# A change to a kernel

A Trainium2 kernel in raw Bass for eight cores. Each change is traced through the code before it is run; then its result is given, and at the end why.

## The inputs

From the reference program:

~~~python
kernel_name = 'mk_decoder_preln_d4_seqx_r8_9e159d'
~~~

The reference program's inputs, by name, type and shape, before any split over the cores:

~~~text
x: float32 [8, 256, 128]
ctx_1024: float32 [8, 64, 128]
mask_1xSxS2_if1: int32 [1, 256, 64]
L0_attn_Wq: float32 [128, 128]
L0_attn_Wk: float32 [128, 128]
L0_attn_Wv: float32 [128, 128]
L0_attn_Wo: float32 [128, 128]
L0_attn_norm_w: float32 [16]
L0_xattn_Wq: float32 [128, 128]
L0_xattn_bq: float32 [128]
L0_xattn_Wk: float32 [128, 128]
L0_xattn_bk: float32 [128]
L0_xattn_Wv: float32 [128, 128]
L0_xattn_bv: float32 [128]
L0_xattn_Wo: float32 [128, 128]
L0_xattn_bo: float32 [128]
L0_ffn_weight: float32 [128, 128]
L0_ffn_bias: float32 [128]
L1_attn_W_kv: float32 [128, 32]
L1_attn_g_kv: float32 [32]
L1_attn_W_kdec: float32 [32, 128]
L1_attn_W_vdec: float32 [32, 128]
L1_attn_W_q: float32 [128, 64]
L1_attn_W_qdec: float32 [64, 128]
L1_attn_W_krope: float32 [128, 512]
L1_attn_W_qrope: float32 [64, 512]
L1_attn_W_o: float32 [128, 128]
L1_ffn_centroids: float32 [16, 128]
L1_ffn_expert_biases: float32 [16]
L1_ffn_Wr: float32 [16, 128, 128]
L1_ffn_br: float32 [16, 128]
L1_ffn_Ws: float32 [2, 128, 128]
L1_ffn_bs: float32 [2, 128]
L2_attn_q_proj_weight: float32 [128, 128]
L2_attn_k_proj_weight: float32 [128, 128]
L2_attn_v_proj_weight: float32 [128, 128]
L2_attn_o_proj_weight: float32 [128, 128]
L2_xattn_Wq: float32 [128, 128]
L2_xattn_bq: float32 [128]
L2_xattn_Wk: float32 [128, 128]
L2_xattn_bk: float32 [128]
L2_xattn_Wv: float32 [128, 128]
L2_xattn_bv: float32 [128]
L2_xattn_Wo: float32 [128, 128]
L2_xattn_bo: float32 [128]
L2_ffn_router_w: float32 [64, 128]
L2_ffn_e_bias: float32 [64]
L2_ffn_gate_w: float32 [64, 128, 64]
L2_ffn_up_w: float32 [64, 128, 64]
L2_ffn_down_w: float32 [64, 64, 128]
L2_ffn_sh_gate_w: float32 [128, 256]
L2_ffn_sh_up_w: float32 [128, 256]
L2_ffn_sh_down_w: float32 [256, 128]
L3_attn_wq: float32 [128, 128]
L3_attn_wk: float32 [128, 128]
L3_attn_wv: float32 [128, 128]
L3_attn_wo: float32 [128, 128]
L3_attn_norm1_w: float32 [128]
L3_attn_norm2_w: float32 [128]
L3_attn_w1: float32 [512, 128]
L3_attn_w2: float32 [128, 512]
L3_attn_w3: float32 [512, 128]
L3_xattn_Wq: float32 [128, 128]
L3_xattn_bq: float32 [128]
L3_xattn_Aq: float32 [16, 128]
L3_xattn_Bq: float32 [128, 16]
L3_xattn_Wf: float32 [256, 128]
L3_xattn_bf: float32 [256]
L3_xattn_Af: float32 [16, 128]
L3_xattn_Bf: float32 [256, 16]
L3_xattn_Wp: float32 [128, 128]
L3_xattn_bp: float32 [128]
L3_xattn_Ap: float32 [16, 128]
L3_xattn_Bp: float32 [128, 16]
L3_ffn_Wr: float32 [8, 128]
L3_ffn_W1: float32 [8, 512, 128]
L3_ffn_b1: float32 [8, 512]
L3_ffn_W2: float32 [8, 128, 512]
L3_ffn_b2: float32 [8, 128]
~~~

## The kernel

This version passes the check below. Parts that the changes do not touch are left out, as marked.

~~~python
from contextlib import ExitStack, contextmanager
import numpy as np
import concourse.bass as bass
from concourse import mybir
F32 = mybir.dt.float32
F32R = mybir.dt.float32r
BF16 = mybir.dt.bfloat16
I32 = mybir.dt.int32
ALU = mybir.AluOpType
ACT = mybir.ActivationFunctionType
X = mybir.AxisListType.X
ds = bass.ds
P = 128
ALL = 8
# ... lines 15 to 17 left out
ALL_TILES = ALL * T
# ... lines 19 to 125 left out
def linear_attention_and_cross(nc, net):
    H, D, G = 8, 16, 2
    J = H // G
    DUO, FIRST = 2, 4
    E1 = D + 1
    w, wx, w8 = net.weights["L0_attn"], net.weights["L0_xattn"], net.weights["L0_ffn"]["W"]
    CROSS, TT, PREPARE = ALL // DUO, DUO * T, ALL
# ... lines 133 to 136 left out
    with layer(nc, net, "l0a") as (sem, sb):
# ... lines 138 to 152 left out
        x_kT, x_vT, key_map = sb("x_kT", [P, ALL * C]), sb("x_vT", [P, ALL * C]), sb("key_map", [P, ALL * C])
        key_bias, masked_bias, row_keep = sb("key_bias", [P, ALL * C]), sb("masked_bias", [P, ALL, T, C]), sb("row_keep", [P, CROSS, TT, C])
        values = sb("values", [C, ALL, P])
# ... lines 156 to 173 left out
        kv_psum, kq_psum, kv_ready, kq_ready = sem("kv_psum"), sem("kq_psum"), sem("kv_ready"), sem("kq_ready")
# ... lines 175 to 179 left out
        V_READS, KQ_READS = 3, 3
# ... lines 181 to 186 left out
        kv_ps, w_ps = ps[:, 7, 0:3 * P], ps[:, 6, 0:3 * P]
        amax_ps = ps[:, 5, 0:P]
        ctx_ps, x_k_ps, x_v_ps, map_ps, bias_ps, values_ps = ps[:, 0, :], ps[:, 1, :], ps[:, 2, :], ps[:, 3, :], ps[:, 0, :], ps[0:C, 1:3, :]
        def x_hT_ps(c):
            return ps[:, 6 + c % 2, :]
        def x_s_ps(c):
            return ps[:, (0, 3)[c % 2], 0:TT * C]
        def x_pT_ps(c):
            return ps[0:C, 1 + c % 2, :]
        def x_y_ps(c):
            return ps[:, 4 + c % 2, :]
        with nc.Block(no_gpsimd_drain=True) as block:
            @block.gpsimd
            def _(pool):
                pool.memset(net.zeros_bf[:], 0.0).then_inc(zeroed, 1)
                pool.memset(v1[:], 0.0).then_inc(cleared, 1)
                pool.memset(state[:], 0.0).then_inc(cleared, 1)
                pool.wait_ge(cleared, 2)
                def counts(b):
                    pool.wait_ge(scaled, 1 if T * (b + 1) <= FIRST else 2)
                    if b > 1:
                        pool.wait_ge(o_psum, b - 1)
                    pool.tensor_copy(v1[:, b % 2, :, :, D:E1], net.rstd[:, b * T:(b + 1) * T].unsqueeze(2).unsqueeze(3).to_broadcast([P, T, H, 1])).then_inc(counted, 1)
                for b in range(2):
                    counts(b)
                for b in range(ALL):
                    duo = b // DUO
                    rows = slice(b % DUO * T * H, (b % DUO + 1) * T * H)
                    pool.wait_ge(raw_ready, b + 1)
                    if duo > 1:
                        pool.wait_ge(rms_step, rms_steps * (duo - 1))
                    pool.tensor_tensor(sq[:, duo % 2, rows], raw[:, duo % 2, rows], raw[:, duo % 2, rows], ALU.mult).then_inc(squared, 1)
                    if b + 2 < ALL:
                        counts(b + 2)
                    if b == 2:
                        make_constants(pool, net, made)
                    if b % DUO == DUO - 1:
                        pool.wait_ge(rms_step, rms_steps * (duo + 1))
                        pool.wait_ge(onT_psum, duo)
                        pool.tensor_tensor(on[:], raw[:, duo % 2, :, 0:D], rms[:].unsqueeze(2).to_broadcast([P, ROWS, D]), ALU.mult).then_inc(on_ready, 1)
                both = [m[:].unsqueeze(1).to_broadcast([P, DUO, T, C]) for m in (keep, penalty)]
                pool.wait_ge(mask_ready, 2)
                pool.wait_ge(map_ready, 2)
                for c in range(CROSS):
                    own = slice(DUO * c, DUO * (c + 1))
                    bias = key_bias[:, DUO * c * C:DUO * (c + 1) * C].rearrange("p (j c) -> p j c", j=DUO).unsqueeze(2).to_broadcast([P, DUO, T, C])
                    pool.tensor_tensor(masked_bias[:, own], bias, both[0], ALU.mult).then_inc(bias_step, 1)
                    pool.wait_ge(bias_step, c + 1)
                    pool.tensor_tensor(masked_bias[:, own], masked_bias[:, own], both[1], ALU.add).then_inc(masked_ready, 1)
                    pool.wait_ge(x_norm_step, norm_steps(EARLY) + (norm_steps(TT) if c == CROSS - 1 else 0))
                    scale = net.rstd[:, c * TT:(c + 1) * TT].rearrange("p (j t) -> p j t", j=DUO).unsqueeze(3).to_broadcast([P, DUO, T, C])
                    pool.tensor_tensor(row_keep[:, c].rearrange("p (j t) c -> p j t c", j=DUO), scale, both[0], ALU.mult).then_inc(keep_ready, 1)
                pool.wait_ge(ctx_ready, 1)
                for j in range(2):
                    pool.tensor_copy(net.ctxT2[:, :, j * C:(j + 1) * C], net.ctxT[:, 0:B * C].rearrange("p (b c) -> p b c", c=C)).then_inc(doubled, 1)
                for c in range(CROSS):
                    pool.wait_ge(x_tail_step, 3 * TT * (c + 1))
                    if c > 1:
                        pool.wait_ge(ends_ready, c - 1)
                    tiles = slice(c * TT, (c + 1) * TT)
                    pool.tensor_tensor(x_centred[:, c % 2], net.x[:, tiles, :], net.mean[:, tiles].unsqueeze(2).to_broadcast([P, TT, P]),
                                       ALU.subtract).then_inc(row_centred, 1)
                pool.wait_ge(doubled, 2)
            @block.tensor
            def _(pe):
                pe.wait_ge(zeroed, 1)
                keep_warm(pe, net, 14)
                pe.wait_ge(net.loaded["L0_attn"], 16)
                pe.wait_ge(centring_ready, 1)
                pe.matmul(w_ps[:, 0:2 * P], centring[:], w["Wkv"], start=True, stop=True)
                pe.matmul(w_ps[:, 2 * P:3 * P], centring[:], w["Wq"], start=True, stop=True).then_inc(w_psum, 1)
                w_k, w_kv, w_v, w_q = W[:, 0:P], W[:, 0:2 * P], W[:, P:2 * P], W[:, 2 * P:3 * P]
                def state_turn(b):
                    if b == 0:
                        pe.wait_ge(amax_ready, 1)
                        pe.transpose(amax_ps, amax[:].to_broadcast([P, P]), ident).then_inc(amax_psum, 1)
                    pe.wait_ge(counted, b + 1)
                    pe.wait_ge(kq_ready, KQ_READS * (b + 1))
                    pe.wait_ge(kv_ready, V_READS * (b + 1))
                    pe.matmul(state_ps.rearrange("p (h e) -> p h e", e=E1), k0[:, b % 2], v1[:, b % 2, 0, :, 0:E1],
                              start=True, stop=True).then_inc(state_psum, 1)
                def diagonal_turn(b):
                    pe.wait_ge(s_ready, T * b)
                    for t in range(T):
                        tokens = slice(t * P, (t + 1) * P)
                        for c in range(2):
                            for i in range(4):
# ... lines 274 to 279 stand in the diff
                    pe.wait_ge(oT_ready, b + 1)
                    pe.wait_ge(raw_ready, b)
                    if b > DUO:
                        pe.wait_ge(tail_step, tail_steps * ((b - 1) // DUO - 1) + 1)
                    for t in range(T):
                        for g in range(G):
                            last = pe.transpose(oTT_ps[:, (t * G + g) * P:(t * G + g + 1) * P],
                                                oT[:, g * S + t * P:g * S + (t + 1) * P], ident)
                    last.then_inc(oTT_psum, 1)
                def project_turn(b):
                    pe.wait_ge(w_ready, 1)
                    pe.wait_ge(net.loaded[f"xT{b * X_LOADS // ALL}"], 16)
                    pe.wait_ge(kv_ready, V_READS * b)
                    tokens = [slice((b * T + t) * P, (b * T + t + 1) * P) for t in range(T)]
                    both = slice(b * S, (b + 1) * S)
                    pe.matmul(kv_ps[:, 0:2 * P], net.xT[:, tokens[0]], w_kv, start=True, stop=True)
                    pe.matmul(kv_ps[:, 2 * P:3 * P], net.xT[:, tokens[1]], w_v, start=True, stop=True).then_inc(kv_psum, 1)
                    pe.wait_ge(state_ready, b)
                    pe.matmul(kq_ps[:, 0:S], w_k, net.xT[:, both], start=True, stop=True)
                    pe.matmul(kq_ps[:, S:2 * S], w_q, net.xT[:, both], start=True, stop=True).then_inc(kq_psum, 1)
                def output_turn(b):
                    def products(g, t):
                        for j in range(J):
                            last = pe.matmul(o_ps[32 * j:32 * j + 32, g * S + t * P:g * S + (t + 1) * P], v1[:, b % 2, t, g * J + j, :],
                                             sT[:, t, g * J + j, :], start=(t == 0), stop=(t == 0 or g == G - 1))
                        return last
                    pe.wait_ge(oT_ready, b)
                    pe.wait_ge(s_ready, T * b + 1)
                    for g in range(G):
                        products(g, 0)
                    pe.wait_ge(state_ready, b + 1)
                    for g in range(G):
                        pe.matmul(o_ps[:, g * S + P:(g + 1) * S], state[:, g * J:(g + 1) * J, :].rearrange("p j e -> p (j e)"), q[:, b % 2, P:S],
                                  start=(g == 0), stop=False)
                    pe.wait_ge(s_ready, T * b + 2)
                    for g in range(G):
                        last = products(g, 1)
                    last.then_inc(o_psum, 1)
                def columns_turn(b):
                    if b % DUO == DUO - 1:
                        duo = b // DUO
                        pe.wait_ge(on_ready, duo + 1)
                        pe.wait_ge(raw_ready, min(b + 2, ALL))
                        for t in range(DUO * T):
                            last = pe.transpose(onT_ps[:, t * P:(t + 1) * P], on[:, t * H:(t + 1) * H, :].rearrange("p h d -> p (h d)"), ident)
                        last.then_inc(onT_psum, 1)
                def final_turn(b):
                    if b % DUO == DUO - 1:
                        pe.wait_ge(wo_ready, 1)
                        pe.wait_ge(onT_ready, b // DUO + 1)
                        for t in range(DUO * T):
                            last = pe.matmul(y_ps[:, t * P:(t + 1) * P], onT[:, t * P:(t + 1) * P], Wo[:], start=True, stop=True)
                        last.then_inc(y_psum, 1)
                def context_turn(_):
                    pe.wait_ge(net.loaded["ctx"], 16)
                    pe.wait_ge(net.loaded["L0_xattn"], 16)
                    pe.wait_ge(s_ready, T * ALL)
                    for n in range(ALL * C // P):
                        last = pe.transpose(ctx_ps[:, n * P:(n + 1) * P], net.ctx[:, n, :], ident)
                    last.then_inc(ctx_psum, 1)
                    pe.wait_ge(ctx_ready, 1)
                    pe.matmul(x_k_ps, wx["Wk"], net.ctxT[:], start=True, stop=True).then_inc(x_kv_psum, 1)
                    pe.matmul(x_v_ps, wx["Wv"], net.ctxT[:], start=True, stop=True).then_inc(x_kv_psum, 1)
                def map_turn(_):
                    pe.wait_ge(x_k_ready, 1)
                    pe.wait_ge(q_centred, 3)
                    pe.matmul(map_ps, WqT[:], x_kT[:], start=True, stop=True).then_inc(map_psum, 1)
                    pe.matmul(bias_ps, wx["bq"].to_broadcast([P, P]), x_kT[:], start=True, stop=True).then_inc(map_psum, 1)
                def values_turn(_):
                    pe.wait_ge(x_v_ready, 1)
                    for b in range(ALL):
                        last = pe.matmul(values_ps[:, b // 4, (b % 4) * P:(b % 4 + 1) * P], x_vT[:, b * C:(b + 1) * C], wx["Wo"], start=True, stop=True)
                    last.then_inc(values_psum, 1)
                def x_input_turn(c):
                    pe.wait_ge(tail_step, tail_steps * c + 1)
                    if c > 1:
                        pe.wait_ge(x_hT_ready, c - 1)
                    if c == 0:
                        pe.wait_ge(state_ready, ALL)
                    if c == 1:
                        pe.wait_ge(kv_ready, V_READS * ALL)
                    for t in range(TT):
                        last = pe.transpose(x_hT_ps(c)[:, t * P:(t + 1) * P], net.x[:, c * TT + t, :], ident)
                    last.then_inc(x_hT_psum, 1)
                def x_score_turn(c):
                    pe.wait_ge(x_hT_ready, c + 1)
                    if c == 0:
                        pe.wait_ge(map_ready, 2)
                    if c > 1:
                        pe.wait_ge(x_s_step, 2 * (c - 2) + 1)
                    for t in range(TT):
                        own = slice((DUO * c + t // T) * C, (DUO * c + t // T + 1) * C)
                        last = pe.matmul(x_s_ps(c)[:, t * C:(t + 1) * C], x_hT[:, c % 2, t * P:(t + 1) * P], key_map[:, own], start=True, stop=True)
                    last.then_inc(x_s_psum, 1)
                def x_probs_turn(c):
                    pe.wait_ge(x_p_ready, TT * (c + 1))
                    if c == 0:
                        pe.wait_ge(values_ready, 1)
                    if c > 1:
                        pe.wait_ge(x_pT_ready, c - 1)
                    for t in range(TT):
                        last = pe.transpose(x_pT_ps(c)[:, t * P:(t + 1) * P], x_p[:, c % 2, t, :], ident)
                    last.then_inc(x_pT_psum, 1)
                def x_output_turn(c):
                    pe.wait_ge(x_pT_ready, c + 1)
                    if c == 0:
                        pe.wait_ge(oT_ready, ALL)
                    if c == 1:
                        pe.wait_ge(tail_step, tail_steps * CROSS)
                    if c > 1:
                        pe.wait_ge(x_tail_step, 3 * TT * (c - 2) + TT)
                    for t in range(TT):
# ... lines 392 to 398 stand in the diff
            @block.scalar
            def _(act):
                def rows_turn(b):
                    duo = b // DUO
                    act.wait_ge(oTT_psum, b + 1)
                    if duo > 1:
                        act.wait_ge(on_ready, duo - 1)
                    act.copy(raw[:, duo % 2, b % DUO * T * H:(b % DUO + 1) * T * H],
                             oTT_ps.rearrange("p (h e) -> p h e", e=32)[:, :, 0:E1]).then_inc(raw_ready, 1)
                def project_turn(b):
                    def values():
                        act.wait_ge(kv_psum, b + 1)
                        act.wait_ge(scaled, 1 if T * (b + 1) <= FIRST else 2)
                        for t in range(T):
                            n = b * T + t
                            act.activation(v1[:, b % 2, t, :, 0:D], kv_ps[:, (t + 1) * P:(t + 2) * P].rearrange("p (h d) -> p h d", h=H), ACT.Copy,
                                           scale=rstd_squared[:, n:n + 1]).then_inc(kv_ready, 1)
                        act.copy(k0[:, b % 2], kv_ps[:, 0:P]).then_inc(kv_ready, 1)
                    if b > 0:
                        values()
                    act.wait_ge(kq_psum, b + 1)
                    for c in range(2):
                        act.activation(kz[:, b % 2, c, :], kq_ps[:, 0:S], ACT.Copy, scale=w["of_side"][:, c:c + 1]).then_inc(kq_ready, 1)
                    act.copy(q[:, b % 2], kq_ps[:, S:2 * S]).then_inc(kq_ready, 1)
                    if b == 0:
                        values()
                def output_turn(b):
                    act.wait_ge(o_psum, b + 1)
                    act.copy(oT[:], o_ps).then_inc(oT_ready, 1)
                def columns_turn(b):
                    if b % DUO == DUO - 1:
                        act.wait_ge(onT_psum, b // DUO + 1)
                        act.copy(onT[:], onT_ps).then_inc(onT_ready, 1)
                act.wait_ge(w_psum, 1)
                act.copy(W[:], w_ps).then_inc(w_ready, 1)
                act.wait_ge(net.loaded["L0_attn"], 16)
                act.activation(Wo[:], w["Wo"], ACT.Copy, scale=w["norm_w"]).then_inc(wo_ready, 1)
                act.wait_ge(cleared, 2)
                def context_turn(_):
                    act.wait_ge(ctx_psum, 1)
                    act.copy(net.ctxT[:], ctx_ps).then_inc(ctx_ready, 1)
                    act.wait_ge(net.loaded["L0_xattn"], 16)
                    act.wait_ge(x_kv_psum, 1)
                    act.activation(x_kT[:], x_k_ps, ACT.Identity, bias=wx["bk"]).then_inc(x_k_ready, 1)
                    act.wait_ge(x_kv_psum, 2)
                    act.activation(x_vT[:], x_v_ps, ACT.Identity, bias=wx["bv"]).then_inc(x_v_ready, 1)
                def map_turn(_):
                    act.wait_ge(map_psum, 1)
                    act.mul(key_map[:], map_ps, x_scale).then_inc(map_ready, 1)
                    act.wait_ge(map_psum, 2)
                    act.mul(key_bias[:], bias_ps, x_scale).then_inc(map_ready, 1)
                def x_input_turn(c):
                    act.wait_ge(x_hT_psum, c + 1)
                    if c > 1:
                        act.wait_ge(x_s_psum, c - 1)
                    act.copy(x_hT[:, c % 2], x_hT_ps(c)).then_inc(x_hT_ready, 1)
                def x_score_turn(c):
                    act.wait_ge(max_ready, c + 1)
                    if c > 1:
                        act.wait_ge(x_pT_psum, c - 1)
                        act.wait_ge(inverted, c - 1)
                    for t in range(TT):
                        act.activation(x_p[:, c % 2, t, :], x_s[:, c % 2, t, :], ACT.Exp, bias=nmax[:, c % 2, t:t + 1],
                                       accum_out=total[:, c % 2, t:t + 1]).then_inc(x_p_ready, 1)
                def x_probs_turn(c):
                    act.wait_ge(x_pT_psum, c + 1)
                    if c > 1:
                        act.wait_ge(x_y_psum, c - 1)
                    act.copy(x_pT[:, c % 2], x_pT_ps(c)).then_inc(x_pT_ready, 1)
                in_turns(act, [(-PREPARE - 3, x_probs_turn, CROSS),
                               (-1, rows_turn, ALL), (-PREPARE, context_turn, 1), (1, project_turn, ALL),
                               (-PREPARE - 1, map_turn, 1), (-PREPARE - 1, x_input_turn, CROSS),
                               (-2, columns_turn, ALL), (0, output_turn, ALL),
                               (-PREPARE - 2, x_score_turn, CROSS)])
            @block.vector
            def _(dve):
                dve.wait_ge(net.loaded["ident"], 16)
                dve.tensor_scalar(centring[:], ident, -1.0 / P, None, ALU.add).then_inc(centring_ready, 1)
                def scales(some, before):
                    norm_scales(dve, net, norm_step, some, before)
                    dve.wait_ge(norm_step, before + norm_steps(some.stop - some.start))
                    dve.tensor_scalar(floor[:, some], net.norm_a[:, some], LN_EPS, None, ALU.mult).then_inc(moments, 1)
                    dve.tensor_tensor(rstd_squared[:, some], net.rstd[:, some], net.rstd[:, some], ALU.mult).then_inc(scaled, 1)
                def statistics(first, last):
                    for n in range(first, last):
                        if n % (ALL_TILES // X_LOADS) == 0:
                            dve.wait_ge(net.loaded[f"x{n * X_LOADS // ALL_TILES}"], 16)
                        dve.bn_stats(net.stats[:, n, :], net.x[:, n, :]).then_inc(moments, 1)
                statistics(0, FIRST)
                dve.wait_ge(moments, FIRST)
                scales(slice(0, FIRST), 0)
                dve.wait_ge(net.loaded["L0_ffn"], 16)
                dve.tensor_reduce(amax[:], w8, X, ALU.max, apply_absolute_value=True).then_inc(amax_ready, 1)
                quantising = Steps(dve, quant_step, 0, SCALE_STEPS + 1 + QUANT_STEPS)
                dve.wait_ge(net.loaded["L0_attn"], 16)
                dve.wait_ge(cleared, 2)
                def scales_turn(b):
                    if b == 0:
                        statistics(FIRST, ALL_TILES)
                        dve.wait_ge(moments, ALL_TILES + 1)
                        scales(slice(FIRST, ALL_TILES), norm_steps(FIRST))
                        dve.wait_ge(moments, ALL_TILES + 2)
                def quantise_turn(b):
                    if b == 0:
                        dve.wait_ge(amax_psum, 1)
                        quantising.done(dve.tensor_reduce(amax_all[:], amax_ps, X, ALU.max))
                    elif b == 3:
                        quantising.settle()
                        fp8_scale(quantising, amax_all[:], w_scale[:], net.w_inverse[:])
                        quantising.done(dve.tensor_scalar(w_scaled[:], w8, w_scale[:], None, ALU.mult))
                        quantising.settle()
                        quantise(quantising, w_scaled[:], w_power[:], net.w_quantised[:])
                        quantising.close()
                def state_turn(b):
                    dve.wait_ge(state_psum, b + 1)
                    dve.wait_ge(o_psum, b)
                    dve.tensor_tensor(state[:, :, 0:E1], state_ps.rearrange("p (h e) -> p h e", e=E1),
                                      w["of_head16"].unsqueeze(2).to_broadcast([P, H, E1]), ALU.mult).then_inc(state_ready, 1)
                def diagonal_turn(b):
                    dve.wait_ge(s_psum, b + 1)
# ... lines 519 to 524 stand in the diff
                    duo = b // DUO
                    own = Steps(dve, rms_step, duo, rms_steps)
                    dve.wait_ge(squared, DUO * (duo + 1))
                    dve.wait_ge(on_ready, duo)
                    own.done(dve.tensor_reduce(var[:], sq[:, duo % 2, :, 0:D], X, ALU.add))
                    lowest = floor[:, duo * DUO * T:(duo + 1) * DUO * T].unsqueeze(2).to_broadcast([P, DUO * T, H])
                    own.done(dve.scalar_tensor_tensor(den[:].rearrange("p (n h) -> p n h", h=H), sq[:, duo % 2, :, D].rearrange("p (n h) -> p n h", h=H),
                                                      LN_EPS, lowest, ALU.mult, ALU.max))
                    own.settle()
                    own.done(dve.scalar_tensor_tensor(var[:], var[:], 1.0 / D, den[:], ALU.mult, ALU.add))
                    own.settle()
                    inverse_root(own, var[:], rms[:], tmp[:])
                    own.close()
                def final_turn(b):
                    if b % DUO == DUO - 1:
                        duo = b // DUO
                        own = Steps(dve, tail_step, duo, tail_steps)
                        dve.wait_ge(y_psum, duo + 1)
                        residual(own, net, duo, y_ps.rearrange("p (t d) -> p t d", d=P), DUO * T)
                        own.close()
                def x_scales(some, before):
                    norm_scales(dve, net, x_norm_step, some, before)
                def early_scales_turn(_):
                    dve.wait_ge(counted, ALL)
                    dve.wait_ge(tail_step, tail_steps * (CROSS - 1))
                    x_scales(slice(0, EARLY), 0)
                def mask_turn(_):
                    dve.wait_ge(net.loaded["mask"], 16)
                    dve.tensor_scalar(keep[:], net.mask[:], 0, None, ALU.not_equal).then_inc(mask_ready, 1)
                    dve.wait_ge(mask_ready, 1)
                    dve.tensor_scalar(penalty[:], keep[:], -1.0, 1.0e9, ALU.add, ALU.mult).then_inc(mask_ready, 1)
                def centre_turn(_):
                    dve.wait_ge(net.loaded["L0_xattn"], 16)
                    dve.bn_stats(q_mean[:, 0:6], wx["WqT"]).then_inc(q_centred, 1)
                    dve.wait_ge(q_centred, 1)
                    dve.bn_aggr(q_mean[:, 6:8], q_mean[:, 0:6]).then_inc(q_centred, 1)
                    dve.wait_ge(q_centred, 2)
                    dve.tensor_scalar(WqT[:], wx["WqT"], q_mean[:, 6:7], None, ALU.subtract).then_inc(q_centred, 1)
                def late_scales_turn(_):
                    dve.wait_ge(tail_step, tail_steps * CROSS)
                    x_scales(slice(EARLY, ALL_TILES), norm_steps(EARLY))
                def values_turn(_):
                    dve.wait_ge(values_psum, 1)
                    dve.tensor_tensor(values[:], values_ps.rearrange("c a (b d) -> c (a b) d", d=P),
                                      wx["bo"][0:C].unsqueeze(1).to_broadcast([C, ALL, P]), ALU.add).then_inc(values_ready, 1)
                def x_score_turn(c):
                    own = Steps(dve, x_s_step, c, 2)
                    by_row = x_s[:, c % 2].rearrange("p t c -> p (t c)")
                    dve.wait_ge(x_s_psum, c + 1)
                    dve.wait_ge(keep_ready, c + 1)
                    if c > 1:
                        dve.wait_ge(x_p_ready, TT * (c - 1))
                    own.done(dve.tensor_tensor(by_row, x_s_ps(c), row_keep[:, c].rearrange("p t c -> p (t c)"), ALU.mult))
                    own.settle()
                    dve.wait_ge(masked_ready, c + 1)
                    own.done(dve.tensor_tensor(by_row, by_row, masked_bias[:, DUO * c:DUO * (c + 1)].rearrange("p b t c -> p (b t c)"), ALU.add))
                    own.settle()
                    own.close()
                    dve.tensor_reduce(nmax[:, c % 2], x_s[:, c % 2], X, ALU.max, negate=True).then_inc(max_ready, 1)
                def x_final_turn(c):
                    dve.wait_ge(x_p_ready, TT * (c + 1))
                    dve.reciprocal(x_rden[:], total[:, c % 2, :]).then_inc(inverted, 1)
                    dve.wait_ge(inverted, c + 1)
                    dve.wait_ge(x_y_psum, c + 1)
                    own = Steps(dve, x_tail_step, c, 3 * TT)
                    for t in range(TT):
                        rows = net.x[:, c * TT + t, :]
                        own.done(dve.scalar_tensor_tensor(rows, x_y_ps(c)[:, t * P:(t + 1) * P], x_rden[:, t:t + 1], rows, ALU.mult, ALU.add))
                    for t in range(TT):
                        dve.wait_ge(x_tail_step, own.turn * own.per_turn + t + 1)
                        own.done(dve.bn_stats(net.stats[:, c * TT + t, :], net.x[:, c * TT + t, :]))
                    for t in range(TT):
                        dve.wait_ge(x_tail_step, own.turn * own.per_turn + TT + t + 1)
                        own.done(dve.bn_aggr(net.moments[:, c * TT + t, :], net.stats[:, c * TT + t, :]))
                    own.close()
                def ffn_scales(some, before):
                    own = Steps(dve, f_norm_step, 1, before)
                    v = net.norm_a[:, some]
                    own.done(dve.tensor_scalar(v, net.var[:, some], 1.0, LN_EPS, ALU.mult, ALU.add))
                    own.settle()
                    inverse_root(own, v, net.rstd[:, some], net.norm_b[:, some])
                def early_ffn_turn(_):
                    dve.wait_ge(x_tail_step, 3 * EARLY)
                    dve.wait_ge(keep_ready, CROSS)
                    ffn_scales(slice(0, EARLY), 0)
                def late_ffn_turn(_):
                    dve.wait_ge(x_tail_step, 3 * ALL_TILES)
                    ffn_scales(slice(EARLY, ALL_TILES), 1 + ROOT_STEPS)
                def x_ends_turn(c):
                    dve.wait_ge(row_centred, c + 1)
# ... lines 615 to 621 stand in the diff
SLOT = P // 2
EXPAND_AT = (1, 2, 4)
def in_turn(eng, steps, turns=B):
    leads = [lead for lead, _ in steps]
    for b in range(-max(0, *leads), turns - min(0, *leads)):
        for lead, step in steps:
            if 0 <= b + lead < turns:
                step(b + lead)
def is_first(b):
    return isinstance(b, int) and b == 0
RANK_Q, RANK_KV, ROPE, RANK_EPS = 64, 32, 32, 1e-6
def head_attention(nc, net, name, rows, pair_rope=False, latent=False):
    NARROW, WIDE = slice(0, P), slice(P, S)
    w = net.weights[name]
    ident, ident_bf = net.ident, net.ident_bf
    of_lane, ones_bf = net.of_lane, net.ones_bf
    scale = (D8 + (ROPE if latent else 0)) ** -0.5
    ps = net.psum
    with layer(nc, net, name) as (sem, sb):
        h, hT = sb("h", [P, T, P]), sb("hT", [P, S])
        qT, kT = sb("qT", [P, S]), sb("kT", [P, S])
        qz, kz = sb("qz", [P, 4, S]), sb("kz", [P, 4, S])
        p = sb("p", [P, 3, H16, P])
        nmax, rest = sb("nmax", [P, 4, H16]), sb("rest", [P, T, H16])
        mz = sb("mz", [P, T, 4 * P], BF16)
        oT = sb("oT", [P, T, 4 * P])
        rden, o = sb("rden", [P, T, H16, 1]), sb("o", [P, T, H16, D8])
        onT = sb("onT", [P, T, P])
        v1, mparts = net.v1, net.mparts
        if pair_rope:
            turned, across = sb("turned", [P, 2, S]), sb("across", [P, 2, S])
            W = sb("W", [P, 5, P])
            scaled = sem("scaled")
            q_w, q_across, k_w, k_across, v_w = (W[:, n, :] for n in range(5))
        elif latent:
            low, low_sq = sb("low", [P, S]), sb("low_sq", [P, T, RANK_KV])
            kv, kvT = sb("kv", [P, T, RANK_KV]), sb("kvT", [RANK_KV, S])
            power, power_root, power_tmp = sb("power", [P, T]), sb("power_root", [P, T]), sb("power_tmp", [P, T])
            Wkv = sb("Wkv", [RANK_KV, 2 * P])
            turned, across = sb("turned", [P, 2, 4, S]), sb("across", [P, 2, 4, S])
            q_rope, k_rope = sb("q_rope", [P, 4, S]), sb("k_rope", [P, 4, S])
            scaled, kv_psum, low_psum, low_ready, squared = sem("scaled"), sem("kv_psum"), sem("low_psum"), sem("low_ready"), sem("squared")
            root_step, kv_ready, kvT_psum, kvT_ready = sem("root_step"), sem("kv_ready"), sem("kvT_psum"), sem("kvT_ready")
            rope_psum, turned_ready, roped = sem("rope_psum"), sem("turned_ready"), sem("roped")
        else:
            q_w, k_w, v_w = w["Wq"], w["Wk"], w["Wv"]
        norm_step, h_ready, hT_psum, hT_ready = sem("norm_step"), sem("h_ready"), sem("hT_psum"), sem("hT_ready")
        k_psum, q_psum, v_psum = sem("k_psum"), sem("q_psum"), sem("v_psum")
        rope_step, q_ready, k_ready, kz_ready, qz_ready, v_ready = (
            sem("rope_step"), sem("q_ready"), sem("k_ready"), sem("kz_ready"), sem("qz_ready"), sem("v_ready"))
        s1_psum, s1_read, m_step, mT_psum, mz_ready = sem("s1_psum"), sem("s1_read"), sem("m_step"), sem("mT_psum"), sem("mz_ready")
        s2_psum, s2_read, o_psum, oT_ready, oTT_psum = sem("s2_psum"), sem("s2_read"), sem("o_psum"), sem("oT_ready"), sem("oTT_psum")
        inverted, on_ready, onT_psum, onT_ready, y_psum = sem("inverted"), sem("on_ready"), sem("onT_psum"), sem("onT_ready"), sem("y_psum")
        kept, tail_step = sem("kept"), sem("tail_step")
        hT_ps, q_ps, k_ps, v_ps = ps[:, 4, 0:S], ps[:, 5, :], ps[:, 6, :], ps[:, 7, 0:T * P]
        if latent:
            hT_ps, q_ps, k_ps, v_ps = ps[:, 6, 0:S], ps[:, 0, :], ps[:, 2, :], ps[:, 3, 0:T * P]
            kv_ps, low_ps, kvT_ps = ps[:, 5, 0:T * RANK_KV], ps[:, 7, 0:S], ps[0:RANK_KV, 1, 0:S]
            rope_ps = tuple(tuple(ps[:, at:at + 2, :].rearrange("p a (g s) -> p (a g) s", s=S) for at in banks) for banks in ((0, 2), (6, 4)))
        mT_ps = ps[:, 7, :].bitcast(BF16)[:, 0:4 * P]
        out_ps = (ps[:, 1, :], ps[:, 0, :])
        rows_ps = (ps[:, 3, :], ps[:, 2, :])
        cols_ps, y_ps = (ps[:, 5, 0:P], ps[:, 4, 0:P]), (ps[:, 7, 0:P], ps[:, 6, 0:P])
        def lane(i):
            return slice(32 * i, 32 * i + 32)
        with nc.Block(no_gpsimd_drain=True) as block:
            @block.gpsimd
            def _(pool):
                if latent:
                    pool.wait_ge(turned_ready, 2)
                    pool.tensor_tensor(k_rope[:], turned[:, 0], across[:, 0], ALU.add).then_inc(roped, 1)
                pool.wait_ge(q_ready, 1)
                pool.tensor_tensor(qz[:], qT[:].unsqueeze(1).to_broadcast([P, 4, S]), of_lane.unsqueeze(2).to_broadcast([P, 4, S]),
                                   ALU.mult).then_inc(qz_ready, 1)
                if pair_rope:
                    for t in range(T):
                        pool.tensor_scalar(net.y[:, t, :], net.x[:, t, :], net.mean[:, t:t + 1], net.rstd[:, t:t + 1],
                                           ALU.subtract, ALU.mult).then_inc(kept, 1)
            @block.tensor
            def _(pe):
# ... lines 702 to 743 left out
                def rows_turn(t):
# ... lines 745 to 828 left out
                rows_turn(1)
                rows_turn(0)
# ... lines 831 to 1751 left out
def quantised_linear(nc, net):
# ... lines 1753 to 1755 left out
    with layer(nc, net, "L0_ffn") as (sem, sb):
# ... lines 1757 to 1771 left out
        with nc.Block(no_gpsimd_drain=True) as block:
# ... lines 1773 to 1798 left out
            def _(dve):
# ... lines 1800 to 1811 left out
                def quantise_turn(b):
# ... lines 1813 to 1828 left out
                in_turn(dve, [(1, quantise_turn), (0, final_turn)], TURNS)
# ... lines 1830 to 1864 left out
def prologue(nc, net, held):
# ... lines 1866 to 1872 left out
    net.ctxT = keep("ctxT", [P, ALL * C], F32)
# ... lines 1874 to 1882 left out
def program(nc, inputs, fields, out, names=tuple(LAYERS)):
    with ExitStack() as held:
# ... lines 1885 to 1899 left out
        net.ctx = held.enter_context(nc.sbuf_tensor("ctx", [P, ALL * C // P, P], F32))
# ... lines 1901 to 2091 left out
~~~

## The check

Each version is built for the chip and then run in the instruction-level simulator with its race detector on. The run must end, and the outputs must be finite and agree with the reference within bounds. A version can fail by a data race, a semaphore race, a deadlock, NaN or inf, wrong values, a read of memory that it has not written, or a refusal by the build. The simulator fills memory that was never written with NaN and refuses most reads of bytes that still belong to an earlier tile.

## Change 1, to the kernel above

~~~diff
--- before.py
+++ after.py
@@ -274,6 +274,13 @@
                                 last = pe.matmul(ps[:, i, (2 * t + c) * P:(2 * t + c + 1) * P], kz[lane(i), b % 2, c, tokens], q[lane(i), b % 2, tokens],
                                                  start=True, stop=True)
                     last.then_inc(s_psum, 1)
+                def open_turn(b):
+                    if b == 0:
+                        diagonal_turn(b)
+                        state_turn(b)
+                    else:
+                        state_turn(b)
+                        diagonal_turn(b)
                 def rows_turn(b):
                     if b == 0:
                         pe.wait_ge(quant_step, 1)
@@ -392,7 +399,7 @@
                         last = pe.matmul(x_y_ps(c)[:, t * P:(t + 1) * P], x_pT[:, c % 2, t * P:(t + 1) * P], values[:, DUO * c + t // T, :], start=True, stop=True)
                     last.then_inc(x_y_psum, 1)
                 in_turns(pe, [(-PREPARE - 2, x_score_turn, CROSS), (-PREPARE - 3, x_probs_turn, CROSS),
-                              (0, state_turn, ALL), (0, diagonal_turn, ALL), (-1, rows_turn, ALL),
+                              (0, open_turn, ALL), (-1, rows_turn, ALL),
                               (-PREPARE, context_turn, 1), (1, project_turn, ALL), (-PREPARE - 1, map_turn, 1), (-PREPARE - 1, x_input_turn, CROSS),
                               (-2, columns_turn, ALL), (-PREPARE - 1, values_turn, 1), (0, output_turn, ALL), (-2, final_turn, ALL),
                               (-PREPARE - 3, x_output_turn, CROSS)])
@@ -519,6 +526,13 @@
                     for t in range(T):
                         dve.tensor_tensor(sT[:, t].rearrange("p (a c) s -> p a c s", c=2), scores(t),
                                           tril_kq.unsqueeze(1).unsqueeze(1).to_broadcast([P, 4, 2, P]), ALU.mult).then_inc(s_ready, 1)
+                def open_turn(b):
+                    if b == 0:
+                        diagonal_turn(b)
+                        state_turn(b)
+                    else:
+                        state_turn(b)
+                        diagonal_turn(b)
                 def rows_turn(b):
                     if b % DUO != DUO - 1:
                         return
@@ -615,7 +629,7 @@
                     dve.tensor_reduce(net.ends[:, c * TT:(c + 1) * TT], x_centred[:, c % 2], X, ALU.max, apply_absolute_value=True).then_inc(ends_ready, 1)
                 in_turns(dve, [(-PREPARE - 2, x_score_turn, CROSS), (-PREPARE - 2, late_scales_turn, 1), (-PREPARE - CROSS - 3, late_ffn_turn, 1), (-PREPARE - 4, x_ends_turn, CROSS),
                                (-PREPARE - 3, x_final_turn, CROSS), (-PREPARE - CROSS - 1, early_ffn_turn, 1),
-                               (0, state_turn, ALL), (0, diagonal_turn, ALL), (0, quantise_turn, ALL), (0, scales_turn, ALL), (-PREPARE, early_scales_turn, 1), (-1, rows_turn, ALL),
+                               (0, open_turn, ALL), (0, quantise_turn, ALL), (0, scales_turn, ALL), (-PREPARE, early_scales_turn, 1), (-1, rows_turn, ALL),
                                (-PREPARE, mask_turn, 1), (-PREPARE + 1, centre_turn, 1), (-PREPARE - 1, values_turn, 1), (-2, final_turn, ALL)])
 H16, D8 = 16, 8
 PAIRS = H16 // 2
~~~

### Trace

1. Hunks in order.
 - PE: a new `open_turn(b)` runs `diagonal_turn` then `state_turn` for `b == 0`, and the reverse otherwise. It touches `kz`, `q`, PSUM banks 0 to 3, `amax_ps` (bank 5), `state_ps`, and `s_psum`, `amax_psum`, `state_psum`.
 - PE list: `(0, state_turn, ALL), (0, diagonal_turn, ALL)` becomes `(0, open_turn, ALL)`.
 - DVE: the same helper. It touches `sT`, `state`, and waits on `s_psum`, `state_psum`, `o_psum`.
 - DVE list: the same replacement.
 No buffer, shape, index or semaphore is new.

2. Turns 1 to 7 on both queues. `open_turn(b)` calls `state_turn(b)` and then `diagonal_turn(b)`, and the two old entries were adjacent with the same lead 0. Turn 3, for example, still issues PE waits `counted >= 4`, `kq_ready >= 12`, `kv_ready >= 12`, the state matmul, then `s_ready >= 6` and the score matmuls. The last turn, 7, likewise keeps `kq_ready >= 24` ahead of its scores. The `else` branch restores the old sequence, so only turn 0 differs. The body of `in_turns` is not printed; the leads show `project_turn` with lead 1, so `project_turn(0)` belongs to the tick before tick 0.

3. Could turn 0 deadlock on DVE? The new order is `diagonal_turn(0)`: `s_psum >= 1`, then `state_turn(0)`: `state_psum >= 1`, `o_psum >= 0`, then `quantise_turn(0)`: `amax_psum >= 1`. PE supplies `s_psum` first, then `amax_psum`, then `state_psum`. PE's `state_turn(0)` needs `amax_ready` (DVE, before its turns), `counted >= 1`, `kq_ready >= 3` and `kv_ready >= 3`. Pool's `counts(0)` needs `scaled >= 1`, which `scales(slice(0, FIRST), 0)` gives before the turns. ACT's `project_turn(0)` needs `kq_psum >= 1`, `kv_psum >= 1` and `scaled >= 1` (2*1 <= 4). None of these depends on DVE's turn 0, so the swapped orders agree and no cycle appears.

4. Does `output_turn(0)` on PE still receive what it waits for? It wants `s_ready >= 1`, `state_ready >= 1`, `s_ready >= 2`. DVE now produces the two `s_ready` increments and then the one `state_ready`. All three are met before `o_psum` becomes 1. Thresholds are unchanged, and each of these semaphores keeps a single incrementing queue.

5. Which waits cover PE's `diagonal_turn(0)`? Its printed body is complete across the two excerpts. It opens with `pe.wait_ge(s_ready, T * b)`, which is `s_ready >= 0` at b = 0 and passes at once. It then issues `pe.matmul(ps[:, i, (2 * t + c) * P:...], kz[lane(i), b % 2, c, tokens], q[lane(i), b % 2, tokens], ...)` for 2 × 2 × 4 = 16 matmuls, and finally `last.then_inc(s_psum, 1)`. No `kq_ready` wait stands in it.

6. Who writes `kz[:, 0]` and `q[:, 0]`? ACT's `project_turn(0)`: `act.wait_ge(kq_psum, b + 1)`, then two activations into `kz[:, b % 2, c, :]` and `act.copy(q[:, b % 2], kq_ps[:, S:2 * S])`, each raising `kq_ready` by 1. So the operands are complete only at `kq_ready = KQ_READS = 3`. The only PE wait for that value at turn 0 is `pe.wait_ge(kq_ready, KQ_READS * (b + 1))` in `state_turn(0)`. That wait came ahead of the scores before the change, and it now follows all 16 matmuls.

7. Does some earlier PE wait imply those writes? PE's waits before tick 0 are `zeroed`, `loaded["L0_attn"]`, `centring_ready`, `w_psum`'s consumer `w_ready >= 1`, `loaded["xT0"]`, `kv_ready >= 0` and `state_ready >= 0`. Only `w_ready` comes from ACT, and `act.copy(W[:], w_ps).then_inc(w_ready, 1)` precedes `kz` and `q` in ACT's program. Indeed ACT cannot begin `kz[:, 0]` until `kq_psum` reaches 1, raised by the last matmul of `project_turn(0)`, which is the PE work directly ahead of the scores. Turns of lead below 0 contribute nothing at tick 0, and other PE entries with lead 0 come later in the list.

8. Can queue order help? The Trainium skill's architecture page states that each engine has its own instruction stream, running in parallel and synchronised only through semaphores. PE's order with itself thus says nothing about ACT's three writes. The PE read of `kz[lane(i), 0, c, tokens]` and `q[lane(i), 0, tokens]` and the ACT writes of the same bytes have no path in either direction: ACT waits on `kq_psum`, signalled before the reads, and PE waits on `kq_ready` only after them.

9. What do the reads hold? Turn 0 is the first printed write to these buffers; most of lines 138 to 186 are left out, so an initial fill cannot be ruled out, though Pool's printed memsets cover only `zeros_bf`, `v1` and `state`. The PE matmuls follow immediately, while ACT must first drain `kq_ps` through an activation, so unwritten NaN bytes would probably be read and flow through `scores(t)` into `sT`. That is a consequence of the same missing order.

10. Remaining places. The scores fill banks 0 to 3; `amax_ps` is in bank 5, so swapping the amax transpose with the scores sets no new overlap between those. `state_ps` is defined in left-out lines, but the state matmul still has its own `kq_ready` and `kv_ready` waits. On DVE, `diagonal_turn(0)` waits `s_psum >= 1` before reading scores, so its own PSUM reads are ordered. Amax arriving later only delays `quantise_turn(0)`, which is still behind `open_turn(0)`.

11. Weighing. The missing `kq_ready >= 3` ahead of the turn-0 scores is present on every schedule: 16 PE reads are unordered against three ACT writes. With the race detector on, that unordered pair is the expected first report; NaN or an unwritten read is the competing symptom of the same defect and ranks after it. The forecast is a failure by a data race on `kz[:, 0]` and `q[:, 0]`.

Verdict before the run: it fails with a data race (chance of passing: 3 in 100).

### Result

The version read memory that it had not written, or went out of bounds.

~~~text
RuntimeError: Attempt to read data for sbuf tensor l0a_kz (id: 57) accessed memory that's uninitialized
~~~

## Trying a fix

Steps 5 to 7 find the fault, and step 9 its symptom: `l0a_kz` (id 57) is `kz`, read by PE's `diagonal_turn(0)` before `kq_ready` reaches 3. The score matmuls need that wait themselves; placed in `diagonal_turn`, it holds for either order of `open_turn`.

~~~diff
--- before.py
+++ after.py
@@ -267,4 +267,5 @@
                               start=True, stop=True).then_inc(state_psum, 1)
                 def diagonal_turn(b):
+                    pe.wait_ge(kq_ready, KQ_READS * (b + 1))
                     pe.wait_ge(s_ready, T * b)
                     for t in range(T):
~~~

`kq_ready >= 3` orders both `kz` writes and the `q` copy before the turn-0 scores. ACT raises it after `kq_psum >= 1`, which PE signals earlier, so no cycle arises; later turns repeat a wait already met. The state matmul keeps its own waits. The remaining risk is that DVE's turn-0 scores no longer follow `state_psum`, which might have ordered something in left-out lines, such as `tril_kq`; that is unlikely after the `L0_attn` wait. Chance of passing: 92 in 100.

The patched version passed the check.

The run confirms that the `kq_ready` wait closes the fault with both turn-0 swaps kept; the patched version was not run on a chip. At b = 0 the scores still precede the waits on `amax_ready`, `counted` and `kv_ready`. In later turns the wait adds no order. The `b == 0` arm of PE's `open_turn` could hold it instead. The forecast's remark on `tril_kq` guessed at left-out lines; the run showed no fault there.

## Why change 1 failed

The deciding rule is the Trainium skill's, on its architecture page: engines run in parallel and synchronise only through semaphores. Before the change, `pe.wait_ge(kq_ready, KQ_READS * (b + 1))` in `state_turn(0)` stood ahead of the scores on PE's queue and covered them too. A chip would be harmed by the swap as well, since PE could multiply stale bytes; not run.

The trace in hindsight. Steps 5 to 8 reached the cause. Step 11 chose the wrong symptom: "that unordered pair is the expected first report". It did not ask whether ACT's write had happened at the moment of the read.

Step 9 already had the answer: turn 0 is the first printed write, and ACT can start only once `kq_psum` arrives, while the PE reads follow with no wait. A read that comes before the first write of its bytes meets unwritten memory. Step 9's reservation about an initial fill in the left-out lines concerned something the message excludes. Its picture of NaN flowing on into `sT` was also wrong, as the read itself was refused.

Step 7 is loose in one place: "Only `w_ready` comes from ACT" passes over `kv_ready`, which ACT raises too. Its threshold there is 0, so it holds nothing and the conclusion stands.

To carry over. When two steps on one engine's queue are swapped, list the waits that the later step inherited from the earlier one. If the uncovered read is a matmul's, of a buffer's first fill, and the writer can start only after a signal sent just before that read, expect an unwritten read rather than a race report.
